# A change to a kernel

A Trainium2 kernel in raw Bass. Each change is traced through the code before it is run; then its result is given, and at the end why.

## The inputs

From the reference program:

~~~python
kernel_name = 'mk_hybrid_d1_jaxref_r8_02cb15'
~~~

The reference program's inputs, by name, type and shape:

~~~text
L0_attn_a_x: float32 [2, 1024, 256]
L0_attn_a_w_qkv: float32 [256, 288]
L0_attn_a_b_qkv: float32 [288]
L0_attn_a_w_fc: float32 [256, 256]
L0_attn_a_b_fc: float32 [256]
L0_attn_b_Wq: float32 [256, 256]
L0_attn_b_Wk: float32 [256, 256]
L0_attn_b_Wv: float32 [256, 256]
L0_attn_b_Wo: float32 [256, 256]
L0_ffn_w12: float32 [8, 256, 256]
L0_ffn_w3: float32 [8, 256, 128]
L0_ffn_router_w: float32 [8, 256]
L0_ffn_expert_bias: float32 [8]
L0_ffn_sw1: float32 [1024, 256]
L0_ffn_sw2: float32 [1024, 256]
L0_ffn_sw3: float32 [256, 1024]
~~~

## The kernel

This version passes the check below. Parts that the changes do not touch are left out, as marked.

~~~python
from contextlib import ExitStack
import numpy as np
import concourse.bass as bass
from concourse import mybir
F32 = mybir.dt.float32
F32R = mybir.dt.float32r
BF16 = mybir.dt.bfloat16
U16 = mybir.dt.uint16
U32 = mybir.dt.uint32
ACT = mybir.ActivationFunctionType
ALU = mybir.AluOpType
AX = mybir.AxisListType
NB, N, E = 2, 1024, 256
H, D = 16, 16
P = 128
T = NB * N
TT = T // P
CH = 512
NCH = T // CH
TC = CH // P
KE = E // P
G = H // 4
STEPS = NB * G
QT = N // P
HALF = QT // 2
NEXP = 8
SHARED = 8
UNITS = SHARED + NEXP
FS = SHARED * NCH
RING = 3
# ... lines 31 to 36 stand in the diff
ROUTE_BEHIND = {0: (0, 1), 1: (2, 3), 2: (4, 5), 6: (6,), 7: (7,)}
FIND_BEHIND = {3: (0, 1), 4: (2, 3), 5: (4, 5)}
FIND = 9
EXPERT_BEHIND = {4: 6, 6: 7}
COMBINE_BEHIND = {e: 2 for e in range(19, 32)}
WIDTH = 3 * E
ROUTE = 2 * TT + 32
EPS = 1e-5
NEG = -1e30
ROWS = 96
ALIBI = 6
# ... lines 48 to 50 left out
SBANKS = 3
KM_BANKS = (0, 1, 2)
SU_BANKS = (3, 6, 7)
def score_units():
    units = []
    for qt in range(QT):
        if qt >= HALF:
            units += [(qt, 0, j, 1, CH, False) for j in range(4)]
        width = P * (qt % HALF + 1)
        share = min(4, CH // width)
        units += [(qt, qt // HALF, j, share, width, True) for j in range(0, 4, share)]
    return units
SU = score_units()
NSU = len(SU) + 1
QUADS = [(kt, part) for kt in range(QT) for part in range(kt // HALF, 2)]
PIECES = 4 * len(QUADS)
LAST_QUAD = (QUADS.index((HALF - 1, 0)), QUADS.index((QT - 1, 1)))
def queries(q):
    kt, part = QUADS[q]
    return max(CH * part, P * kt), CH * (part + 1)
def last_quad(S, q):
    kt, part = QUADS[q]
    same = [n for n, (k, a) in enumerate(QUADS) if a == part and k % 2 == kt % 2]
    at = same.index(q)
    n = len(QUADS) * S + same[at - 1] - (len(QUADS) if at == 0 else 0)
    return n if n >= 0 else None
def units_behind_pieces(lead):
    work = np.array([queries(n // 4)[1] - queries(n // 4)[0] + P for n in range(PIECES)], float)
    at = np.append(0, np.arange(STEPS)[:, None] + np.cumsum(work)[None, :] / work.sum())
    cost = np.array([share * width + P for _, _, _, share, width, _ in SU] + [4 * CH], float)
    through = np.cumsum(cost) / cost.sum()
    behind = [[] for _ in at]
    n = 0
    for s in range(1, STEPS):
# ... lines 85 to 90 left out
FC_BEHIND = {10 + 3 * t: t for t in range(QT)}
PV_LAG = 2
PV_BEHIND = 1
INVERT_AT, DIVIDE_AT = (3, 21), (14, 34)
QKV = [[("kv", 0), ("q", 0), ("q", 1)],
       [("q", 0), ("q", 1), ("k", 0), ("k", 1), ("v", 0), ("v", 1)]]
SPLIT = [3, 4]
PBUFS = 6
def qkv_index(l, c, m):
    return (l and NCH * len(QKV[0])) + len(QKV[l]) * c + m
def split_index(l, c, m):
# ... lines 102 to 107 stand in the diff
def split_product(pe, out, terms):
    for n, (lh, ll, rh, rl) in enumerate(terms):
        pe.matmul(out, lh, rh, start=n == 0, stop=False)
        pe.matmul(out, ll, rh, start=False, stop=False)
        last = pe.matmul(out, lh, rl, start=False, stop=n == len(terms) - 1)
    return last
def program(nc, x, w_a, b_a, fc_a, b_fc, w_b, fc_b, w_units, router, ebias, iota, consts, slopes, krows, out):
    x_v = x.rearrange("b (t p) e -> p (b t) e", p=P)
    out_v = out.rearrange("b (t p) e -> p (b t) e", p=P)
    w_a_v = w_a.rearrange("(k p) m -> p k m", p=P)
    w_b_v = w_b.rearrange("(k p) m -> p k m", p=P)
    router_v = router.rearrange("(k p) m -> p k m", p=P)
    q_parts = [nc.dram_tensor(f"q_parts{l}", (NB, 3, D, H, N), BF16).ap() for l in range(2)]
    inverses = nc.dram_tensor("inverses", (2 * STEPS, 2, 4, CH), F32).ap()
    k_parts = [nc.dram_tensor(f"k_parts{l}", (NB, 3, D, (1, H)[l], N), BF16).ap() for l in range(2)]
    rows = nc.dram_tensor("rows", (T, E), F32).ap()
    outs = nc.dram_tensor("outs", (SLOTS, E), F32).ap()
    rows_v = rows.rearrange("(t p) e -> p t e", p=P)
    outs_v = outs.rearrange("(i a p) e -> i p a e", a=2, p=P)
    with ExitStack() as ctx:
        def sb(name, shape, dt):
            return ctx.enter_context(nc.sbuf_tensor(name, shape, dt))
        def sem(name):
            return ctx.enter_context(nc.semaphore(name))
        xs = sb("xs", [P, TT, E], F32)
        st = sb("st", [P, TT, 6], F32)
        mv = sb("mv", [P, TT, 2], F32)
        ve = sb("ve", [P, TT], F32)
        rstd = sb("rstd", [P, TT], F32)
        zero = sb("zero", [P, 1], F32)
        mhalf = sb("mhalf", [P, TC], F32)
        cst = sb("cst", [P, 5, P], F32)
        before_it, all_ones = cst[:, 3, :], cst[:, 4, :]
        ident = cst[:, 0, :]
        cstb = sb("cstb", [P, 3, P], BF16)
        identb, mask_q, mask_k = cstb[:, 0, :], cstb[:, 1, :], cstb[:, 2, :]
        bias_a = sb("bias_a", [P, 3], F32)
        wp_h, wp_l = (sb(f"wp_{n}", [P, KE, 768], F32R) for n in "hl")
        wfc = sb("wfc", [P, G // 2, E], F32)
        bias_fc = sb("bias_fc", [P, E], F32)
        rt_h, rt_l = (sb(f"rt_{n}", [P, KE, P], F32R) for n in "hl")
        ebb = sb("ebb", [P, NEXP], F32)
        steps_in = sb("steps_in", [P, NEXP + TT + 2 * SPAIRS + P + 1], F32)
        iota8, tile_starts, tile_nos = steps_in[:, 0:NEXP], steps_in[:, NEXP:NEXP + TT], steps_in[:, NEXP + TT:NEXP + TT + 2 * SPAIRS]
        columns, own_row = steps_in[:, NEXP + TT + 2 * SPAIRS:-1], steps_in[:, -1:]
        share = sb("share", [P, 2, TT], F32)
        posf = sb("posf", [P, 2, TT], F32)
        pos = sb("pos", [P, 2, TT], U32)
        pos_part = sb("pos_part", [P, 2, 2 * TT], U32)
        pos_partf = sb("pos_partf", [P, 2, 2 * TT], F32)
        source_f = sb("source_f", [P, 2 * SPAIRS], F32)
        source = sb("source", [P, 2 * SPAIRS], U32)
        tail = sb("tail", [P, 2 * SPAIRS, NEXP], F32)
        owner = sb("owner", [P, 2, 2 * SPAIRS], F32)
        offset = sb("offset", [P, 2 * SPAIRS], U32)
        mc = sb("mc", [P, 2, 4, QT], F32)
        mab = sb("mab", [P, 2, 2, 4, HALF], F32)
        nmx = sb("nmx", [32, 2, 3, P], BF16)
        nmr = sb("nmr", [32, P], F32)
        sums = sb("sums", [32, 2, 2, CH // 8], F32)
        kb = 1024
        size = [32 * kb, 32 * kb, 48 * kb, 32 * kb, 8 * kb, 4 * kb, 6 * kb]
        base = [((nc.sbuf_base + 63) // 64) * 64]
        for n in size:
            base.append(base[-1] + n)
        ctx.enter_context(nc.sbuf_tensor("arena", [P, base[-1] - nc.sbuf_base], mybir.dt.uint8))
        def region(r, plan):
            at, found = base[r], []
            for name, shape, dt in plan:
                found.append(nc.alloc_sbuf_tensor_at(name, shape, dt, offset=at))
                at += int(np.prod(shape[1:])) * (2 if dt == BF16 else 4)
            assert at <= base[r] + size[r], (name, at - base[r])
            return found
        (pt,) = region(0, [("pt", [P, 2, 4, N], F32)])
        xt_h, xt_l = region(0, [(f"xt_{n}", [P, KE, T], F32R) for n in "hl"])
        ot, inv = region(1, [("ot", [P, G // 2, T], F32), ("inv", [P, 2, N], F32)])
        yb, yr, hml = region(1, [("yb", [P, 2, CH], F32), ("yr", [P, 2, CH], F32), ("hml", [P, PBUFS, 3, CH], BF16)])
        (wexp_raw,) = region(1, [("wexp_raw", [P, NEXP * WIDTH], F32)])
        (wexp_l,) = region(1, [("wexp_l", [P, NEXP * WIDTH], F32R)])
        at = base[1] + 24 * kb
# ... lines 188 to 195 left out
        qs, ks = region(2, [(f"{n}s", [P, SBANKS, 4, N], BF16) for n in "qk"])
        (wu,) = region(2, [("wu", [P, RING, 2, WIDTH], F32R)])
        (wu_raw,) = region(2, [("wu_raw", [P, RING, 2, WIDTH], F32)])
        hf, sg = (nc.alloc_sbuf_tensor_at(n, [P, 2, CH], F32, offset=base[2] + (18 + 4 * m) * kb)
                  for m, n in enumerate(("hf", "sg")))
        hh, hl = (nc.alloc_sbuf_tensor_at(n, [P, 2, CH], F32R, offset=base[2] + (26 + 4 * m) * kb)
                  for m, n in enumerate(("hh", "hl")))
        rows_out = nc.alloc_sbuf_tensor_at("rows_out", [P, 3, 2, E], F32, offset=base[2] + 34 * kb)
        in_tile = nc.alloc_sbuf_tensor_at("in_tile", [P, 2 * TT, P], BF16, offset=base[2] + 40 * kb)
        xn2 = nc.alloc_sbuf_tensor_at("xn2", [P, 2, TC, E], F32, offset=base[2] + 34 * kb)
        back = nc.alloc_sbuf_tensor_at("back", [P, GBUFS, E], F32, offset=base[2] + 34 * kb)
# ... lines 207 to 209 left out
        at_tile = nc.alloc_sbuf_tensor_at("at_tile", [P, 2 * TT, 2, 2 * SPAIRS], BF16, offset=base[3] + 24 * kb)
        is_tile = nc.alloc_sbuf_tensor_at("is_tile", [P, 2 * TT, 2 * SPAIRS], BF16, offset=base[3] + 29 * kb)
        sg8 = nc.alloc_sbuf_tensor_at("sg8", [NEXP, NCH, CH], F32, offset=base[3] + 24 * kb)
# ... lines 213 to 220 left out
        su_ps = [ctx.enter_context(nc.psum_tensor(f"su_ps{n}", [P, CH], F32)) for n in range(2)]
        bank = [st_ps[0][:, 0:CH], st_ps[0][:, CH:N], st_ps[1][:, 0:CH], st_ps[1][:, CH:N],
                o_ps[:, 0:CH], o_ps[:, CH:N], su_ps[0][:, :], su_ps[1][:, :]]
        x_in = [sem(f"x_in{c}") for c in range(NCH)]
        bias_in, router_in, inv_zeroed, bias_added = (sem(n) for n in ("bias_in", "router_in", "inv_zeroed", "bias_added"))
        const_in, wraw_in, wfc_in, unit_in = sem("const_in"), sem("wraw_in"), sem("wfc_in"), [sem(f"unit_in{n}") for n in range(RING)]
        const_ready, w_split, ones_set = sem("const_ready"), sem("w_split"), sem("ones_set")
        early_split, unit_high_done, unit_low_done, exp_split, exp_high_done, exp_low_done = (
            sem(n) for n in ("early_split", "unit_high_done", "unit_low_done", "exp_split", "exp_high_done", "exp_low_done"))
        wexp_in, vp_set = [sem(f"wexp_in{e}") for e in range(NEXP)], sem("vp_set")
        rows_kept, find_step, found, found_used, source_done = (
            sem(n) for n in ("rows_kept", "find_step", "found", "found_used", "source_done"))
        rank_done, rank_used, pos_done, owner_done = sem("rank_done"), sem("rank_used"), sem("pos_done"), sem("owner_done")
        rows_arrived, outs_out = [sem(f"rows_arrived{n}") for n in range(RPAIRS)], [sem(f"outs_out{n}") for n in range(3)]
        rtr_done, rxh_done, rxl_done, rup_done, rsilu_done, rh_done, rht_done, rhh_done, rhl_done, rdown_done, ry_done = (
            sem(n) for n in ("rtr_done", "rxh_done", "rxl_done", "rup_done", "rsilu_done", "rh_done", "rht_done",
                             "rhh_done", "rhl_done", "rdown_done", "ry_done"))
        back_in, combined, shared_added = [sem(f"back_in{n}") for n in range(GBUFS)], sem("combined"), sem("shared_added")
        ln_stats, ln_aggr, ln_var, ln_rstd, xn_done = (sem(n) for n in ("ln_stats", "ln_aggr", "ln_var", "ln_rstd", "xn_done"))
        tr_done, xth_done, xtl_done = sem("tr_done"), sem("xth_done"), sem("xtl_done")
        qkv_done, evac_done, vt_done, vc_done = sem("qkv_done"), sem("evac_done"), sem("vt_done"), sem("vc_done")
        high_done, rest_done, mid_done, parts_done = (sem(n) for n in ("high_done", "rest_done", "mid_done", "parts_done"))
        parts_out = [sem(f"parts_out{n}") for n in range(PBUFS)]
        stk_in = [sem(f"stk_in{n}") for n in range(SBANKS)]
        max_in = [sem(f"max_in{n}") for n in range(SBANKS)]
        keys_in = [sem("keys_in0"), sem("keys_in1")]
# ... lines 247 to 253 stand in the diff
            sem(n) for n in ("rt_done", "sig_done", "rtt_done", "rt_used", "rt_step"))
        g_ready, u_ready, silu_done, h_done, hh_done, hl_done, down_done = (
            sem(n) for n in ("g_ready", "u_ready", "silu_done", "h_done", "hh_done", "hl_done", "down_done"))
        out_sent = sem("out_sent")
        def step_no(l, s):
            return STEPS * l + s
        def stk_count(l, s):
            before, own = turns(l, s)
            return 16 * (TERMS * before + (TERMS, 2 * TERMS + 1)[l] * own)
        def max_count(l, s):
            before, own = turns(l, s)
# ... lines 265 to 271 left out
        def unit_turn(f, n):
            return divmod(2 * SHARED * f + n, RING)
        def place(e):
            pair, r = divmod(e, 2 * SHARED)
# ... lines 276 to 280 left out
        block = ctx.enter_context(nc.Block())
        @block.sync
        def _(sp):
            for c in range(NCH):
                sp.dma_start(xs[:, TC * c:TC * c + TC, :], x_v[:, TC * c:TC * c + TC, :]).then_inc(x_in[c], 16)
                if c == 0:
                    sp.dma_start(cst[:, :, :], consts).then_inc(const_in, 16)
# ... lines 288 to 295 left out
            def send_parts(l, c):
                for m in range(SPLIT[l]):
# ... lines 298 to 301 left out
                    b, late = divmod(c, NCH // NB)
                    dst = parts[l][b].rearrange("t d h n -> (d h) t n")
                    rows = D if kind == "kv" else P
                    sp.dma_start(dst[rows * mt:rows * mt + rows, :, CH * late:CH * late + CH],
                                 hml[0:rows, n % PBUFS, :, :]).then_inc(parts_out[n % PBUFS], 16)
            def load_stack(l, s):
                b, g = divmod(s, G)
                for term, (pq, pk) in enumerate(PRODUCTS):
                    rows = slice(D * term, D * term + D)
                    sp.dma_start(qs[rows, s, :, :], q_parts[l][b, pq, :, 4 * g:4 * g + 4, :]).then_inc(stk_in[s], 16)
                    if l:
                        sp.dma_start(ks[rows, s, :, :], k_parts[l][b, pk, :, 4 * g:4 * g + 4, :]).then_inc(stk_in[s], 16)
                if l:
                    sp.dma_start(qs[ROWS:ROWS + ALIBI, s, :, :].bitcast(U16),
                                 slopes[:, 4 * g:4 * g + 4, :]).then_inc(stk_in[s], 16)
            def load_key_rows():
                sp.dma_start(ks[ROWS:ROWS + ALIBI + 3, :, :, :].rearrange("p r j n -> p (r j) n").bitcast(U16),
                             krows.unsqueeze(1).to_broadcast([ALIBI + 3, 4 * SBANKS, N])).then_inc(keys_in[0], 16)
            def load_keys(b):
                for term, (_, pk) in enumerate(PRODUCTS):
                    sp.dma_start(ks[D * term:D * term + D, b, 0, :], k_parts[0][b, pk, :, 0, :]).then_inc(keys_in[b], 16)
                sp.dma_start(ks[ROWS:ROWS + 3, b, 0, :].bitcast(U16), krows[ALIBI:, :]).then_inc(keys_in[b], 16)
            def send_maxima(l, s):
                r, S = s % SBANKS, step_no(l, s)
                sp.wait_ge(nm_done, S + 1)
                for part in range(3):
                    row = ROWS + l * ALIBI + part
                    sp.dma_start(qs[row:row + 1, r, :, :], nmx[:, S % 2, part, :]).then_inc(max_in[r], 16)
            def gather_sums(S, part):
                sp.wait_ge(ou_done, 2 * S + part + 1)
                sp.dma_start(sums[:, 0, part, :], ou[D * (1 - S % 2):P:32, CH * part:CH * part + CH]).then_inc(sums_in, 16)
            def spread_inverses(S, part):
# ... lines 334 to 336 left out
                if S % STEPS == 0 and part == 0:
                    sp.wait_ge(inv_zeroed, S // STEPS + 1)
                for j in range(4):
                    row = 32 * j + D * (S % 2)
                    sp.dma_start(inv[row:row + D, S % 2, CH * part:CH * part + CH],
                                 inverses[S, part, j].partition_broadcast(D)).then_inc(inv_in, 16)
            def attention(l):
# ... lines 344 to 347 left out
                for b in range(NB):
# ... lines 349 to 356 left out
                    else:
                        for s in range(1, SBANKS):
# ... lines 359 to 363 left out
                for s in range(STEPS):
                    S = step_no(l, s)
# ... lines 366 to 371 left out
                    if s + 1 < STEPS:
                        send_maxima(l, s + 1)
                S = step_no(l, STEPS - 1)
                spread_inverses(S, 0)
                sp.wait_ge(st_ready, PIECES * STEPS * (l + 1))
# ... lines 377 to 420 left out
        @block.gpsimd
        def _(pool):
            pool.memset(mhalf[:, :], -0.5).then_inc(ones_set, 1)
            pool.memset(zero[:, :], 0.0).then_inc(ones_set, 1)
            def rstds(p, first=0, end=NCH):
                for c in range(first, end):
                    t = slice(TC * c, TC * c + TC)
                    pool.wait_ge(ln_aggr, TT * p + TC * (c + 1))
                    pool.tensor_scalar(ve[:, t], mv[:, t, 1], EPS, None, ALU.add).then_inc(ln_var, 1)
                    pool.wait_ge(ln_var, NCH * p + c + 1)
                    pool.tensor_tensor(rstd[:, t], ve[:, t], mhalf[:, :], ALU.pow).then_inc(ln_rstd, 1)
            def last_parts(l):
                for y in range(split_index(l, 0, 0), split_index(l, NCH, 0)):
                    pool.wait_ge(mid_done, y + 1)
                    pool.tensor_tensor(hml[:, y % PBUFS, 2, :], yr[:, y % 2, :], hml[:, y % PBUFS, 1, :], ALU.subtract).then_inc(parts_done, 1)
            def zero_inverses(l):
# ... lines 437 to 445 stand in the diff
                if n:
                    pool.wait_ge(wraw_in, 16 * (n + 1))
                    pool.tensor_copy(hi, wraw[:, :, 0:m]).then_inc(w_split, 1)
                pool.wait_ge(w_split, 2 * n + 1)
                pool.tensor_tensor(lo, wraw[:, :, 0:m], hi.bitcast(F32), ALU.subtract).then_inc(w_split, 1)
            def split_unit(f, n):
                turn, r = unit_turn(f, n)
                pool.wait_ge(unit_in[r], 16 * (turn + 1))
                pool.tensor_copy(wu[:, r, 0, :], wu_raw[:, r, 1, :]).then_inc(early_split, 1)
                pool.wait_ge(early_split, 2 * (RING * f + n) + 1)
                pool.tensor_tensor(wu[:, r, 1, :], wu_raw[:, r, 1, :], wu[:, r, 0, :].bitcast(F32), ALU.subtract).then_inc(early_split, 1)
            def split_expert(f, e):
                cols = slice(WIDTH * e, WIDTH * e + WIDTH)
                if e == 0:
                    pool.wait_ge(pv_done, len(QUADS) * STEPS * (f + 1))
# ... lines 461 to 464 left out
            def fetch_rows(f):
                pool.wait_ge(rows_kept, 16 * NCH * (f + 1))
                pool.wait_ge(source_done, f + 1)
                for i in range(SPAIRS):
                    n = SPAIRS * f + i
                    if i >= RPAIRS:
                        pool.wait_ge(rtr_done, n - RPAIRS + 1)
                    for a in range(2):
                        pool.indirect_dma_start(rows_in[:, n % RPAIRS, a, :], None, rows, bass.IndirectOffsetOnAxis(
                            ap=source[:, 2 * i + a:2 * i + a + 1], axis=0)).then_inc(rows_arrived[n % RPAIRS], 16)
            def gather(f):
                for b, count in enumerate(outs_count(SPAIRS * (f + 1))):
                    pool.wait_ge(outs_out[b], count)
                for n in range(2 * TT):
                    t, j = divmod(n, 2)
                    wait(pool, combined, 2 * TT * f + n - GBUFS + 1)
# ... lines 481 to 487 stand in the diff
                split_unit(f, 2)
                for e in range(POOL_EXPERTS):
                    split_expert(f, e)
                fetch_rows(f)
                gather(f)
            pool.wait_ge(ones_set, 2)
            rstds(0, 0, 1)
            split_weights(0, wp_h[:, :, 0:3 * P], wp_l[:, :, 0:3 * P], 3 * P)
            rstds(0, 1)
            last_parts(0)
# ... lines 498 to 511 stand in the diff
            def transpose_chunk(p, c):
                pe.wait_ge(xn_done, TT * p + TC * (c + 1))
                for k in range(KE):
                    out_b, before = tr_bank(p, c, k)
                    if before is not None:
                        pe.wait_ge(xtl_done, KE * NCH * p + before + 1)
                    for t in range(TC):
                        last = pe.transpose(out_b[:, P * t:P * t + P], normal_rows(p, c)[:, t, P * k:P * k + P], ident)
                    last.then_inc(tr_done, 1)
            def qkv(l):
                transpose_chunk(2 * l, 0)
# ... lines 523 to 526 left out
                for c in range(NCH):
                    pe.wait_ge(xtl_done, KE * (NCH * 2 * l + c + 1))
                    tok = slice(CH * c, CH * c + CH)
                    for m, (kind, mt) in enumerate(QKV[l]):
# ... lines 531 to 535 left out
                        if kind == "v":
                            for t in range(2):
                                tt = TC * c + 2 * mt + t
                                ts = slice(P * tt, P * tt + P)
                                last = split_product(pe, out_b[:, E * t:E * t + E], [
                                    (xt_h[:, k, ts], xt_l[:, k, ts], wp_h[:, k, 2 * E:], wp_l[:, k, 2 * E:]) for k in range(KE)])
                        else:
                            col = P * (m if l == 0 else {"q": 0, "k": 2}[kind] + mt)
                            last = split_product(pe, out_b, [
                                (wp_h[:, k, col:col + P], wp_l[:, k, col:col + P], xt_h[:, k, tok], xt_l[:, k, tok])
                                for k in range(KE)])
                        last.then_inc(qkv_done, 1)
                    if l == 0:
                        n = qkv_index(l, c, 0)
                        pe.wait_ge(evac_done, n + 1)
                        for t in range(TC):
                            last = pe.transpose(bank[4 + n % 4][:, 32 * t:32 * t + 32],
                                                yb[0:32, split_index(l, c, 0) % 2, P * t:P * t + P], ident[0:32, 0:32])
                        last.then_inc(vt_done, 1)
                    if c + 2 < NCH:
                        transpose_chunk(2 * l, c + 2)
            def key_stack(l, s):
                return (lambda j: ks[:, s // G, 0, :]) if l == 0 else (lambda j: ks[:, s % SBANKS, j, :])
            def query_major(l, s, u):
                qt, half, j0, share, width, diagonal = SU[u]
                n = NSU * step_no(l, s) + u
                if u == 0:
                    pe.wait_ge(stk_in[s % SBANKS], stk_count(l, s))
                    if l == 0 and s == G:
# ... lines 565 to 567 left out
                rows = ROWS + l * ALIBI
                for a in range(share):
                    c0 = a * width
                    last = pe.matmul(out_b[:, c0:c0 + width], qs[0:rows, s % SBANKS, j0 + a, P * qt:P * qt + P],
                                     key_stack(l, s)(j0 + a)[0:rows, CH * half:CH * half + width],
                                     start=True, stop=not diagonal)
                    if diagonal:
                        last = pe.matmul(out_b[:, c0 + width - P:c0 + width], identb, mask_q, start=False, stop=True)
                last.then_inc(su_ready, 1)
            def transpose_maxima(l, s):
                S = step_no(l, s)
                n = NSU * S + NSU - 1
                pe.wait_ge(mc_done, S + 1)
                pe.wait_ge(su_used, n - len(SU_BANKS) + 1)
                pe.transpose(bank[SU_BANKS[n % len(SU_BANKS)]][0:32, 0:P], mc[:, S % 2, :, :].rearrange("p j t -> p (j t)"), ident).then_inc(su_ready, 1)
            def key_major(l, s, q, j):
                n = PIECES * step_no(l, s) + 4 * q + j
                if q == 0 and j == 0:
                    pe.wait_ge(max_in[s % SBANKS], max_count(l, s))
                wait(pe, p_ready, n - len(KM_BANKS) + 1)
# ... lines 588 to 594 stand in the diff
                    last = pe.matmul(bank[KM_BANKS[n % len(KM_BANKS)]][:, lo - CH * part:lo - CH * part + P], identb, mask_k, start=False, stop=True)
                last.then_inc(st_ready, 1)
            def values(l, s, q):
                S = step_no(l, s)
                b, g = divmod(s, G)
# ... lines 600 to 607 stand in the diff
                                     stop=kt == (QT if part else HALF) - 1)
                last.then_inc(pv_done, 1)
            def attention(l):
                pe.wait_ge(evac_done, qkv_index(l, NCH - 1, len(QKV[l]) - 1) + 1)
                if l == 0:
                    pe.wait_ge(vc_done, NCH)
                pe.wait_ge(keys_in[0], 16 * (TERMS + 1 + l))
                for u in range(NSU - 1):
                    query_major(l, 0, u)
                transpose_maxima(l, 0)
                for ahead, u in UNITS_BEFORE:
                    query_major(l, ahead, u)
                for n in range(PIECES * STEPS):
                    s, piece = divmod(n, PIECES)
                    q, j = divmod(piece, 4)
                    key_major(l, s, q, j)
                    if j == PV_BEHIND and n // 4 >= PV_LAG:
                        values(l, *divmod(n // 4 - PV_LAG, len(QUADS)))
# ... lines 626 to 630 left out
                    if s == STEPS - 1 and piece in FC_BEHIND:
                        output_projection(l, FC_BEHIND[piece])
                for q in range(len(QUADS) - PV_LAG, len(QUADS)):
                    values(l, STEPS - 1, q)
            def output_projection(l, tt):
                n, t = divmod(TT * l + tt, 2)
                if tt == 0:
                    pe.wait_ge(wfc_in, 16 * (l + 2))
                    pe.wait_ge(su_used, NSU * STEPS * (l + 1))
                if tt in (0, QT, QT + HALF):
                    pe.wait_ge(ot_done, 2 * STEPS * l + {0: 2 * G, QT: 2 * STEPS - 1, QT + HALF: 2 * STEPS}[tt])
                if t == 0 and tt >= 4:
                    pe.wait_ge(fc_added, n - 1)
                for i in range(G // 2):
                    last = pe.matmul(bank[6 + n % 2][:, E * t:E * t + E], ot[:, i, P * tt:P * tt + P], wfc[:, i, :],
                                     start=i == 0, stop=i == G // 2 - 1)
                if t:
                    last.then_inc(fc_done, 1)
            def route(f, c):
                if c == 0:
                    pe.wait_ge(w_split, 4)
                    pe.wait_ge(ou_done, 2 * STEPS * (f + 1))
# ... lines 653 to 655 left out
                tok = slice(CH * c, CH * c + CH)
                split_product(pe, bank[4 + c], [(rt_h[:, k, :], rt_l[:, k, :], xt_h[:, k, tok], xt_l[:, k, tok])
                                                for k in range(KE)]).then_inc(rt_done, 1)
            def transpose_scores(f, c):
                pe.wait_ge(sig_done, NCH * f + c + 1)
                for t in range(TC):
                    last = pe.transpose(bank[4 + c][:, NEXP * t:NEXP * t + NEXP], sg8[:, c, P * t:P * t + P], ident[0:NEXP, 0:NEXP])
                last.then_inc(rtt_done, 1)
            def between(l):
                p = 2 * l + 1
                for c in range(2):
                    transpose_chunk(p, c)
                    output_projection(l, QT + 2 * c)
                    output_projection(l, QT + 2 * c + 1)
# ... lines 670 to 673 left out
                for tt in range(QT + HALF, TT):
# ... lines 675 to 681 left out
            def up(f, e):
                s = FS * f + e
                u, c = place(e)
                _, r = unit_turn(f, e // 2)
                tok = slice(CH * c, CH * c + CH)
# ... lines 687 to 703 left out
            def down(f, e):
                s = FS * f + e
                u, c = place(e)
                _, r = unit_turn(f, e // 2)
# ... lines 708 to 714 left out
                for t in range(TC):
# ... lines 716 to 719 left out
                    for n, (left, right) in enumerate(terms):
                        last = pe.matmul(out_b, left, right, start=u == 0 and n == 0 and t % 2 == 0,
                                         stop=u == SHARED - 1 and n == 2, skip_group_check=True)
                last.then_inc(down_done, 1)
            def count_ranks(f):
# ... lines 725 to 727 left out
                pe.matmul(bank[2][:, 0:TT * NEXP], before_it, taken, start=True, stop=True)
                pe.matmul(bank[2][:, TT * NEXP:2 * TT * NEXP], all_ones, taken, start=True, stop=True).then_inc(rank_done, 1)
            def find_sources(f):
                pe.wait_ge(find_step, FIND * f + 8)
                wait(pe, h_done, FS * f + 6)
                for n in range(2 * TT):
                    last = pe.matmul(bank[2][:, 0:4 * SPAIRS], in_tile[:, n, :], at_tile[:, n, :, :].rearrange("p a h -> p (a h)"),
                                     start=n == 0, stop=n == 2 * TT - 1)
                last.then_inc(found, 1)
            def routed(f):
                at = {}
                def turn_rows(i):
# ... lines 740 to 745 left out
                    for a in range(2):
                        for k in range(KE):
                            last = pe.transpose(bank[n % 2][:, 2 * P * k + P * a:2 * P * k + P * a + P],
                                                rows_in[:, n % RPAIRS, a, P * k:P * k + P], ident)
                    last.then_inc(rtr_done, 1)
                def up_rows(i):
# ... lines 752 to 760 left out
                    for a in range(2):
                        ts = slice(P * a, P * a + P)
                        w = at[2 * i + a]
                        last = split_product(pe, bank[2 + n % 2][:, E * a:E * a + E], [
                            (rx_h[:, n % 2, k, ts], rx_l[:, n % 2, k, ts], wexp_h[:, bass.ds(w + E * k, E)], wexp_l[:, bass.ds(w + E * k, E)])
                            for k in range(KE)])
                    last.then_inc(rup_done, 1)
                def turn_hidden(i):
# ... lines 769 to 774 left out
                    for a in range(2):
                        last = pe.transpose(bank[4 + n % 2][:, P * a:P * a + P], rh[:, n % 2, a, :], ident)
                    last.then_inc(rht_done, 1)
                def down_rows(i):
# ... lines 779 to 784 left out
                    for a in range(2):
                        ts = slice(P * a, P * a + P)
                        w = at.pop(2 * i + a)
                        last = split_product(pe, bank[6 + n % 2][:, E * a:E * a + E], [
                            (rh_h[:, n % 2, ts], rh_l[:, n % 2, ts], wexp_h[:, bass.ds(w + 2 * E, E)], wexp_l[:, bass.ds(w + 2 * E, E)])])
                    last.then_inc(rdown_done, 1)
# ... lines 791 to 816 left out
            pe.wait_ge(const_ready, 3)
# ... lines 818 to 823 left out
        @block.scalar
        def _(act):
            def x_hi(p, c):
                for k in range(KE):
                    n = KE * (NCH * p + c) + k
                    act.wait_ge(tr_done, n + 1)
                    act.copy(xt_h[:, k, CH * c:CH * c + CH], tr_bank(p, c, k)[0]).then_inc(xth_done, 1)
            def qkv(l):
                x_hi(2 * l, 0)
                x_hi(2 * l, 1)
                for c in range(NCH):
                    for m, (kind, mt) in enumerate(QKV[l]):
# ... lines 836 to 838 left out
                        if kind == "v":
# ... lines 840 to 842 left out
                            for t in range(2):
                                for odd in range(2):
                                    dst = vp[:, tt + t, :, D * odd:D * odd + D].rearrange("p (g o j) d -> p g o j d", o=2, j=4)
                                    last = act.copy(dst[:, :, odd, :, :],
                                                    values[:, t, :, odd, :].rearrange("p g (j d) -> p g j d", d=D))
                            last.then_inc(evac_done, 1)
# ... lines 849 to 859 left out
            def load_stack(l, s, term):
                b, g = divmod(s, G)
                r = s % SBANKS
                rows = slice(D * term, D * term + D)
                pq, pk = PRODUCTS[term]
                if term == 0:
                    act.wait_ge(st_ready, PIECES * (step_no(l, s - SBANKS) + 1))
                act.dma_start(qs[rows, r, :, :], q_parts[l][b, pq, :, 4 * g:4 * g + 4, :]).then_inc(stk_in[r], 16)
                if l:
                    act.dma_start(ks[rows, r, :, :], k_parts[l][b, pk, :, 4 * g:4 * g + 4, :]).then_inc(stk_in[r], 16)
                if l and term == 0:
                    act.dma_start(qs[ROWS:ROWS + ALIBI, r, :, :].bitcast(U16),
                                  slopes[:, 4 * g:4 * g + 4, :]).then_inc(stk_in[r], 16)
            def attention(l):
                def take_output(S, part):
                    act.wait_ge(pv_done, len(QUADS) * S + 1 + LAST_QUAD[part])
                    wait(act, ot_done, 2 * S + part - 1)
                    act.copy(ou[:, CH * part:CH * part + CH], o_ps[:, CH * part:CH * part + CH]).then_inc(ou_done, 1)
                for s in range(STEPS):
                    S = step_no(l, s)
                    for n in range(PIECES):
                        q, j = divmod(n, 4)
                        kt, part = QUADS[q]
                        lo, hi = queries(q)
                        i = PIECES * S + n
                        act.wait_ge(st_ready, i + 1)
                        if last_quad(S, q) is not None:
                            act.wait_ge(pv_done, last_quad(S, q) + 1)
                        act.activation(pt[:, kt % 2, j, lo:hi], bank[KM_BANKS[i % len(KM_BANKS)]][:, lo - CH * part:hi - CH * part], ACT.Exp,
                                       scale=1 / np.sqrt(D)).then_inc(p_ready, 1)
                        if 1 <= s < STEPS - 2 and n in LOAD_BEHIND:
# ... lines 891 to 895 left out
                take_output(step_no(l, STEPS - 1), 1)
            def route(f, first, end):
                for c in range(first, end):
                    act.wait_ge(rt_done, NCH * f + c + 1)
                    act.activation(sg8[:, c, :], bank[4 + c][0:NEXP, :], ACT.Sigmoid).then_inc(sig_done, 1)
            def hidden(f, e):
# ... lines 902 to 907 left out
                act.copy(hh[:, e % 2, :], hf[:, e % 2, :]).then_inc(hh_done, 1)
            def routed(f):
                def rows_high(i):
# ... lines 911 to 913 left out
                    act.copy(rx_h[:, n % 2, :, :].rearrange("p k m -> p (k m)"), bank[n % 2]).then_inc(rxh_done, 1)
# ... lines 915 to 920 left out
                def hidden_high(i):
# ... lines 922 to 924 left out
                    act.copy(rh_h[:, n % 2, :], bank[4 + n % 2][:, 0:2 * P]).then_inc(rhh_done, 1)
                def take_rows(i):
# ... lines 927 to 929 left out
                    act.copy(rows_out[:, n % 3, :, :].rearrange("p a e -> p (a e)"), bank[6 + n % 2]).then_inc(ry_done, 1)
# ... lines 931 to 945 left out
            def unit_high(f, n):
                turn, r = unit_turn(f, n)
                act.wait_ge(unit_in[r], 16 * (turn + 1))
                act.copy(wu[:, r, 0, :], wu_raw[:, r, 1, :]).then_inc(unit_high_done, 1)
            def expert_high(f, e):
                cols = slice(WIDTH * e, WIDTH * e + WIDTH)
                act.wait_ge(wexp_in[e], 16 * (f + 1))
                act.copy(wexp_h[:, cols], wexp_raw[:, cols]).then_inc(exp_high_done, 1)
# ... lines 954 to 956 left out
                    expert_high(f, EXPERT_BEHIND[e])
                if e % 2 and RING <= (e + 3) // 2 < 2 * SHARED:
                    unit_high(f, (e + 3) // 2)
            def feed_forward(f):
                for e in range(2 * SHARED):
                    unit_item(f, e)
                routed(f)
                for e in range(2 * SHARED, FS):
                    unit_item(f, e)
            act.wait_ge(ones_set, 2)
            act.activation(vp[:, :, :, :].rearrange("p t h d -> p (t h d)"), mhalf[:, 0:1].to_broadcast([P, TT * H * 32]),
                           ACT.Identity, scale=-2.0).then_inc(ones_set, 1)
            act.wait_ge(const_in, 16)
            act.copy(cstb[:, :, :], cst[:, 0:3, :]).then_inc(const_ready, 1)
            act.wait_ge(const_ready, 1)
            act.copy(mc[:, 0, 0, 0:1], cst[:, 0, 0:1]).then_inc(const_ready, 2)
            act.wait_ge(wraw_in, 16)
            act.copy(wp_h[:, :, 0:3 * P], wraw[:, :, 0:3 * P]).then_inc(w_split, 1)
            act.wait_ge(bias_in, 16)
            for l in range(2):
                qkv(l)
                attention(l)
                for c in range(3):
                    x_hi(2 * l + 1, c)
                route(l, 0, 2)
                x_hi(2 * l + 1, 3)
                route(l, 2, NCH)
                feed_forward(l)
        @block.vector
        def _(dve):
# ... lines 987 to 1007 left out
            def lows(p, c):
                for k in range(KE):
                    n = KE * (NCH * p + c) + k
                    dve.wait_ge(xth_done, n + 1)
                    dve.tensor_tensor(xt_l[:, k, CH * c:CH * c + CH], tr_bank(p, c, k)[0],
                                      xt_h[:, k, CH * c:CH * c + CH].bitcast(F32), ALU.subtract).then_inc(xtl_done, 1)
# ... lines 1014 to 1050 left out
            def maximum(l, s, u):
                qt, half, j0, share, width, _ = SU[u]
                S = step_no(l, s)
# ... lines 1054 to 1061 left out
            def maxima_parts(l, s):
                S = step_no(l, s)
# ... lines 1064 to 1066 left out
                dve.tensor_tensor(mc[:, a, :, HALF:QT], mab[:, a, 0, :, :], mab[:, a, 1, :, :], ALU.max).then_inc(mc_done, 1)
# ... lines 1068 to 1079 left out
            def divide(l, s, part):
                b, g = divmod(s, G)
                n0 = N * b + CH * part
                half = slice(CH * part, CH * part + CH)
                dve.wait_ge(inv_in, 64 * (2 * step_no(l, s) + part + 1))
                own = ot[:, g // 2, n0:n0 + CH]
                if g % 2 == 0:
                    dve.tensor_tensor(own, ou[:, half], inv[:, 0, half], ALU.mult).then_inc(ot_done, 1)
                else:
                    n = 2 * (STEPS // 2 * l + s // 2) + part
                    dve.tensor_tensor(ou[:, half], ou[:, half], inv[:, 1, half], ALU.mult).then_inc(odd_done, 1)
                    dve.wait_ge(odd_done, n + 1)
                    dve.tensor_tensor(own, own, ou[:, half], ALU.add).then_inc(ot_done, 1)
            def attention(l):
# ... lines 1094 to 1096 left out
                for s in range(STEPS):
                    if s + 1 < STEPS:
                        for u in range(NSU - 1):
                            for part in range(2):
                                if s and u == INVERT_AT[part]:
                                    invert(step_no(l, s - 1), part)
# ... lines 1103 to 1106 left out
                invert(step_no(l, STEPS - 2), 0)
                divide(l, STEPS - 2, 0)
                invert(step_no(l, STEPS - 2), 1)
# ... lines 1110 to 1116 left out
            def between(l):
# ... lines 1118 to 1121 left out
                divide(l, STEPS - 2, 1)
# ... lines 1123 to 1127 left out
                invert(step_no(l, STEPS - 1), 0)
                divide(l, STEPS - 1, 0)
                lows(p, 0)
                add_projection(l, 4)
                invert(step_no(l, STEPS - 1), 1)
# ... lines 1133 to 1136 left out
                divide(l, STEPS - 1, 1)
# ... lines 1138 to 1146 left out
            def route(f, stage):
# ... lines 1148 to 1176 left out
                if stage == 3:
# ... lines 1178 to 1181 left out
                    dve.tensor_tensor_scan(cum[:, :, :].rearrange("p e t -> p (e t)"), all_ones, filled[:, :, :].rearrange("p e t -> p (e t)"),
# ... lines 1183 to 1189 left out
                if stage == 4:
# ... lines 1191 to 1194 left out
                    dve.tensor_tensor_scan(few[:, 3, :], all_ones[:, 0:NEXP], few[:, 2, :], 0.0, ALU.mult, ALU.add).then_inc(rt_step, 1)
# ... lines 1196 to 1203 left out
                if stage == 5:
# ... lines 1205 to 1212 left out
                    dve.tensor_tensor(tail[:, :, :], tile_nos.unsqueeze(2).to_broadcast([P, 2 * SPAIRS, NEXP]),
                                      few[:, 3, :].unsqueeze(1).to_broadcast([P, 2 * SPAIRS, NEXP]), ALU.is_ge).then_inc(rt_step, 1)
# ... lines 1215 to 1246 left out
            def find(f, stage):
# ... lines 1248 to 1261 left out
                if stage == 2:
                    dve.wait_ge(find_step, done + 4)
                    dve.tensor_scalar(at_tile[:, :, 0, :], is_tile[:, :, :], own_row, None, ALU.mult).then_inc(find_step, 1)
                    for j in range(2):
                        half = slice(TT * j, TT * j + TT)
                        last = dve.tensor_tensor(at_tile[:, half, 1, :], is_tile[:, half, :],
                                                 tile_nos[:, 0:TT].unsqueeze(2).to_broadcast([P, TT, 2 * SPAIRS]), ALU.mult)
                    last.then_inc(find_step, 1)
                if stage in (3, 4):
                    if stage == 3:
                        dve.wait_ge(rows_kept, 16 * NCH * (f + 1))
                    for n in range(TT * (stage - 3), TT * (stage - 2), TT // 2):
                        part = [P, TT // 2, P]
                        last = dve.tensor_tensor(in_tile[:, n:n + TT // 2, :], columns.unsqueeze(1).to_broadcast(part),
                                                 low[:, n:n + TT // 2].unsqueeze(2).to_broadcast(part), ALU.is_equal)
                    last.then_inc(find_step, 1)
# ... lines 1278 to 1285 left out
            def unit_low(f, n):
                _, r = unit_turn(f, n)
# ... lines 1288 to 1303 left out
            def add_shared(f, c):
                pair, r = divmod(c, 2)
# ... lines 1306 to 1308 left out
                for half in range(2):
                    t = TC * c + 2 * half
                    rows = xs[:, t:t + 2, :].rearrange("p t e -> p (t e)")
                    dve.tensor_tensor(rows, bank[4 + 2 * r + half], rows, ALU.add).then_inc(shared_added, 1)
            def combine(f, n):
                t, j = divmod(n, 2)
# ... lines 1315 to 1347 left out
            def feed_forward(f):
# ... lines 1349 to 1354 left out
                for e in range(2 * SHARED, FS):
                    unit_item(f, e)
                    for _ in range(COMBINE_BEHIND.get(e, 0)):
# ... lines 1358 to 1372 left out
            for l in range(2):
                qkv(l)
                attention(l)
                between(l)
                feed_forward(l)
def parts_of(a):
    found = []
    for _ in range(3):
        bits = a.astype(np.float32).view(np.uint32) & 0xFFFF0000
        found.append((bits >> 16).astype(np.uint16))
        a = a - bits.view(np.float32)
    return found
def shape_constants():
    p = np.arange(P)
    c = np.zeros((P, 5, P), np.float32)
    c[p, 0, p] = 1
    c[:, 1, :] = np.where(p[None, :] > p[:, None], NEG, 0)
    c[:, 2, :] = np.where(p[:, None] > p[None, :], NEG, 0)
    c[:, 3, :] = p[:, None] < p[None, :]
    c[:, 4, :] = 1
    slope = (0.5 ** (np.arange(1, H + 1, dtype=np.float32) * 8.0 / H)).astype(np.float32)
    s = np.stack(parts_of(4 * slope) * 2)
    slopes = np.ascontiguousarray(np.broadcast_to(s[:, :, None], (ALIBI, H, N)))
    n = np.arange(N, dtype=np.float32)
    high = parts_of(np.floor(n / 8) * 8)[0]
    low = parts_of(n % 8)[0]
    one = parts_of(np.ones(N, np.float32))[0]
    krows = np.stack([high] * 3 + [low] * 3 + [one] * 3)
    counts = np.concatenate([np.arange(NEXP), P * np.arange(TT), np.arange(2 * SPAIRS), np.arange(P)]).astype(np.float32)
    iota = np.concatenate([np.broadcast_to(counts, (P, len(counts))), p[:, None].astype(np.float32)], 1)
    return c, slopes, krows, iota
def kernel(**inputs):
    import concourse.bacc as bacc
    from concourse.bass_utils import run_bass_kernel_spmd
    def get(name):
        return np.asarray(inputs["L0_" + name])
# ... lines 1409 to 1411 left out
    w_a = np.concatenate([w_qkv[:, E:], w_qkv[:, :P - 2 * D], by_dim(w_qkv[:, :E])], 1)
    b_a = np.concatenate([b_qkv[E:], b_qkv[:P - 2 * D], by_dim(b_qkv[:E])]).reshape(3, P).T
    def fc_rows(w):
        return w.reshape(G // 2, 2, 4, D, E).transpose(2, 1, 3, 0, 4).reshape(P, G // 2, E)
    fc_a, fc_b = fc_rows(get("attn_a_w_fc")), fc_rows(get("attn_b_Wo").T)
    w_b = np.concatenate([by_dim(get("attn_b_Wq").T), by_dim(get("attn_b_Wk").T), get("attn_b_Wv").T], 1)
    router = np.zeros((E, P), np.float32)
    router[:, :NEXP] = get("ffn_router_w").T
    def unit_weights(gate, upw, down):
        def rows(w):
            return w.T.reshape(KE, P, P).transpose(1, 0, 2).reshape(P, E)
        return np.concatenate([rows(gate), rows(upw), down.T], 1)
    def expert_weights(w12, w3):
        return np.concatenate([w12.T.reshape(KE, P, E).transpose(1, 0, 2).reshape(P, KE * E), w3.T], 1)
# ... lines 1426 to 1429 left out
    arrays = {
        "x": get("attn_a_x"), "w_a": w_a, "b_a": b_a, "fc_a": fc_a, "b_fc": get("attn_a_b_fc"), "w_b": w_b, "fc_b": fc_b,
        "w_units": np.stack(units), "router": router, "ebias": get("ffn_expert_bias"), "iota": iota,
# ... lines 1433 to 1435 left out
    arrays = {f"{k}_dram": np.ascontiguousarray(v) for k, v in arrays.items()}
# ... lines 1437 to 1441 left out
~~~

## The check

Each version is built for the chip and then run in the instruction-level simulator with its race detector on. The run must end, and the outputs must be finite and agree with the reference within bounds. A version can fail by a data race, a semaphore race, a deadlock, NaN or inf, wrong values, a read of memory that it has not written, or a refusal by the build. The simulator fills memory that was never written with NaN and refuses most reads of bytes that still belong to an earlier tile.

## Change 1, to the kernel above

~~~diff
--- before.py
+++ after.py
@@ -31,6 +31,7 @@
 SPAIRS = (2 * T // P + NEXP) // 2
 SLOTS = 2 * SPAIRS * P
 GBUFS = 8
+ROOTS_AT = 5
 RPAIRS = 4
 POOL_EXPERTS = 6
 LATE = 2 * SHARED - RING
@@ -102,6 +103,10 @@
     return (l and NCH * SPLIT[0]) + SPLIT[l] * c + m
 def turns(l, s):
     return (l and len(range(s % SBANKS, STEPS, SBANKS))), s // SBANKS + 1
+def masks_after(l, s):
+    return l == 0 or s % G > 0
+def mask_turn(l, s):
+    return sum(masks_after(*divmod(n, STEPS)) for n in range(STEPS * l + s))
 def wait(eng, sem, count):
     if not isinstance(count, int) or count > 0:
         eng.wait_ge(sem, count)
@@ -247,7 +252,7 @@
         su_ready, su_used, mc_done, nm_step, nm_done = (sem(n) for n in ("su_ready", "su_used", "mc_done", "nm_step", "nm_done"))
         st_ready, p_ready, pv_done, ou_done, inv_done, ot_done = (
             sem(n) for n in ("st_ready", "p_ready", "pv_done", "ou_done", "inv_done", "ot_done"))
-        odd_done = sem("odd_done")
+        odd_done, masked = sem("odd_done"), sem("masked")
         sums_in, inv_out, inv_in = sem("sums_in"), sem("inv_out"), sem("inv_in")
         fc_done, fc_added = sem("fc_done"), sem("fc_added")
         rt_done, sig_done, rtt_done, rt_used, rt_step = (
@@ -437,9 +442,22 @@
                 for n in range(PBUFS):
                     pool.wait_ge(parts_out[n], batch_parts_out(l, NB - 1, n))
                 pool.memset(inv[:, :, :], 0.0).then_inc(inv_zeroed, 1)
-            def add_bias():
+            def mask_exponentials(l, s):
+                S = step_no(l, s)
+                for q in range(len(QUADS)) if masks_after(l, s) else ():
+                    kt, _ = QUADS[q]
+                    lo, _ = queries(q)
+                    if lo == P * kt:
+                        block = pt[:, kt % 2, :, lo:lo + P]
+                        pool.wait_ge(p_ready, PIECES * S + 4 * q + 4)
+                        pool.affine_select(block, block, [[0, 4], [1, P]], ALU.is_ge, 0.0, base=0, channel_multiplier=-1).then_inc(masked, 1)
+                        if S == 1:
+                            add_bias(2 * kt, 2 * kt + 2)
+                        if s == STEPS - 1 and kt == ROOTS_AT:
+                            rstds(2 * l + 1, 0, 1)
+            def add_bias(first, end):
                 pool.wait_ge(wfc_in, 32)
-                for t in range(TT):
+                for t in range(first, end):
                     pool.wait_ge(xn_done, t + 1)
                     pool.tensor_tensor(xs[:, t, :], xs[:, t, :], bias_fc[:, :], ALU.add).then_inc(bias_added, 1)
             def split_weights(n, hi, lo, m):
@@ -481,7 +499,7 @@
                     pool.indirect_dma_start(back[:, n % GBUFS, :], None, outs,
                                             bass.IndirectOffsetOnAxis(ap=pos[:, j, t:t + 1], axis=0)).then_inc(back_in[n % GBUFS], 16)
             def feed_forward(f):
-                rstds(2 * f + 1, 0, 2)
+                rstds(2 * f + 1, 1, 2)
                 split_unit(f, 0)
                 split_unit(f, 1)
                 rstds(2 * f + 1, 2)
@@ -498,14 +516,18 @@
             zero_inverses(0)
             split_weights(1, rt_h[:, :, :], rt_l[:, :, :], P)
             pool.wait_ge(qkv_done, NCH * len(QKV[0]))
+            mask_exponentials(0, 0)
             split_weights(2, wp_h[:, :, :], wp_l[:, :, :], 768)
-            add_bias()
+            for s in range(1, STEPS):
+                mask_exponentials(0, s)
             feed_forward(0)
             pool.wait_ge(rdown_done, SPAIRS)
             pool.memset(vp[:, :, :, :].rearrange("p t h d -> p (t h d)"), 1.0).then_inc(vp_set, 1)
             rstds(2)
             last_parts(1)
             zero_inverses(1)
+            for s in range(STEPS):
+                mask_exponentials(1, s)
             feed_forward(1)
         @block.tensor
         def _(pe):
@@ -588,7 +610,7 @@
                 rows = ROWS + l * ALIBI + 3
                 kt, part = QUADS[q]
                 lo, hi = queries(q)
-                diagonal = lo == P * kt
+                diagonal = lo == P * kt and not masks_after(l, s)
                 last = pe.matmul(bank[KM_BANKS[n % len(KM_BANKS)]][:, lo - CH * part:hi - CH * part], key_stack(l, s)(j)[0:rows, P * kt:P * kt + P],
                                  qs[0:rows, s % SBANKS, j, lo:hi], start=True, stop=not diagonal)
                 if diagonal:
@@ -600,8 +622,10 @@
                 kt, part = QUADS[q]
                 if kt == 0:
                     wait(pe, ou_done, 2 * S - 1 + part)
+                lo, hi = queries(q)
+                if lo == P * kt and masks_after(l, s):
+                    pe.wait_ge(masked, QT * mask_turn(l, s) + kt + 1)
                 pe.wait_ge(p_ready, PIECES * S + 4 * q + 4)
-                lo, hi = queries(q)
                 for j in range(4):
                     last = pe.matmul(o_ps[32 * j:32 * j + 32, lo:hi], vp[:, QT * b + kt, 4 * g + j if l else 4 * (g % 2), :],
                                      pt[:, kt % 2, j, lo:hi], start=kt == 0,
~~~

### Trace

1. Hunks in order.
- `ROOTS_AT = 5`: a Python constant.
- `masks_after`, `mask_turn`: choose the steps masked after the exponential and count them.
- `masked`: one new semaphore.
- `mask_exponentials`: Pool works in place on `pt`, waits on `p_ready`, increments `masked`, and calls ranged `add_bias` (`xs`, `bias_added`) and `rstds(2*l+1, 0, 1)` (`ve`, `rstd`, `ln_var`, `ln_rstd`).
- `feed_forward`: its first roots start at chunk 1.
- Pool's main order: masks around `split_weights(2)`, the single `add_bias()` removed.
- `key_major`: no mask matmul on masked steps. `values`: a new wait on `masked`, `lo, hi` moved up.

2. Constants. G=4, STEPS=8, QT=8, HALF=4. QUADS is (0,0),(0,1),(1,0),(1,1),(2,0),(2,1),(3,0),(3,1),(4,1),(5,1),(6,1),(7,1): 12 quads, PIECES=48. `lo == P * kt` holds at q=0,2,4,6,8,9,10,11. At (0,1) lo is 512 and not 0. So there is exactly one block per kt, in rising kt, 8 increments per masked step.

3. Do the counts of `masked` match? PE waits for `QT * mask_turn(l, s) + kt + 1`. At (0,0), kt=0 that is 1; at (0,7), kt=7 it is 64. At (1,1), mask_turn counts 8 steps of layer 0 and skips (1,0), so kt=0 waits for 65, Pool's next increment. At (1,5) the turns are 8+3=11, so 89; Pool's earlier masked steps are 11. Last: (1,7), kt=7 gives 13*8+8=112, the total of 14 steps. One engine increments, in one order, so no other increment meets a wait.

4. Is the mask the same triangle? `mask_k` is `p[:, None] > p[None, :]` set to NEG: key (partition) above query (column). `affine_select` with `[[0, 4], [1, P]]`, base 0, `channel_multiplier=-1`, `is_ge` keeps column - partition >= 0 and otherwise puts 0.0. The block starts at `lo` = 128*kt, where both indices start equal, and j has step 0. Same triangle; 0 is what exp(NEG) gives.

5. Operand legality. `pt` is `[P, 2, 4, N]` F32 in SBUF; the view is [128, 4, 128], partition on dim 0. No PSUM operand, as the Trainium skill's GPSIMD page requires. Input and output are the identical view. The name `block` in `mask_exponentials` is local to that function and does not disturb `@block.tensor`.

6. Can the unmasked exponential be inf? The maxima still come from `query_major`, which masks, so future keys may exceed the maximum. In layer 0 there is no position term and only scaled scores differ. In layer 1 the position term is slope times key index: head 0 has slope 0.707, times 127 about 90, beyond what fp32 exp holds (about 88.7). Heads 0 to 3 are the g=0 steps, and `s % G > 0` keeps the PE mask there. Head 4 has 0.177*127, about 22, which is finite. A select also discards the large value rather than multiplying it. The exclusion line covers the dangerous heads; the score spread itself depends on inputs not printed.

7. Is the `pt` block ordered against its writers and readers? ScalarE writes `pt[:, kt % 2, j, lo:hi]` and increments `p_ready`; Pool waits for `PIECES * S + 4 * q + 4`, all four j. PE's `values` waits on both `masked` and `p_ready`. The next writer of that slot, say q=4 (kt=2, part 0), waits `pv_done` past `last_quad` = q 0, whose matmul waited for the mask of kt=0. For q=0 of the next step, `same` is [0, 4] and the earlier quad is (2,0) of the former step, whose pv also follows its mask. Part 1 writes columns from 512, disjoint from a kt<4 block. The chain holds through PE.

8. `key_major`: when `diagonal` is False the first matmul has `start=True, stop=True` and carries the `st_ready` increment through `last`. On (1,0) and (1,4) the pair remains and no `masked` is expected. Both sides use the same predicate.

9. Pool's order in layer 0: could `mask_exponentials(0, 0)` before `split_weights(2)` starve something? That mask needs only step-0 exponentials. `split_weights(2)` writes `wp_h`, still after `qkv_done` at 12, and waits `wraw_in` for 48. Masks of step 1 now depend on that load. The lines in which sync loads that weight are left out; previously add_bias, needed by the projections of step 7, also sat behind it, so it cannot come after attention. Whether it could wait for a step after 0 is not shown.

10. `add_bias(2 * kt, 2 * kt + 2)` at S==1 for kt=0..7 covers t=0..15 once, in the old order. It waits for `wfc_in` at 32, the same count `output_projection(0, 0)` needs, and `xn_done` t+1, all reached in qkv. S is 9 at (1,1), so layer 1 does not repeat it. `bias_added` totals 16 before step 7's projections.

11. Can `rstds(2*l+1, 0, 1)` deadlock? It stands after the mask of kt=5 (q=9) in the last step and delays masks of kt=6 and 7. PE issues `values` for q=10 and 11 after the whole loop, since `range(len(QUADS) - PV_LAG, len(QUADS))`. Projections 0 to 7 are issued behind pieces 10..31 and need `ot_done` for batch 0 only. Hence everything PE gives for tokens 0..3 is issued before the stalled values.

12. Might VectorE reach chunk 0's `ln_aggr` only after part 1 of the last step? Its aggregation lines are left out, but `lows(p, 0)` is printed before `invert(step_no(l, STEPS - 1), 1)`. `lows` needs transposed chunk 0, thus `rstd` chunk 0, thus its aggregation. Before it stand at most `divide` of step 6 and part 0 of step 7. Part 0 needs `pv_done` through LAST_QUAD[0] = 6, issued in the loop. `spread_inverses(S, 0)` on sync precedes its final `st_ready` wait. No cycle through kt=6.

13. Root counts: chunk 0 then `rstds(2f+1, 1, 2)` then 2 on; `ln_var` waits `NCH * p + c + 1` remain consecutive. `rstds(2)` for p=2 still comes after p=1. Both l=0 and l=1 have masks at s=7, so chunk 0 is never skipped.

14. Reuse of region 0 by `xt_h`: ScalarE's `x_hi(2l+1, 0)` waits `tr_done`, from transposes behind the last values; the Trainium skill's TensorE page has matmuls completing in program order, and those values followed the last mask.

15. Weighing: no certain fault appears. The riskiest new access is Pool's in-place write of `pt`, closed by `pe.wait_ge(masked, QT * mask_turn(l, s) + kt + 1)` together with ScalarE's `pv_done` wait. Remaining doubt is a deadlock from the unseen weight load, then overflow. The forecast is a pass.

Verdict before the run: it passes the check (chance of passing: 82 in 100).

### Result

The version passed the check.

## Why change 1 passed

A near version produced NaN or inf:

~~~text
NonfiniteError: dt.float32@st_ps0_set:[[1024, 128], [1, 512]]_acted has 7 nonfinite elements, 0.01068115234375%
~~~

From that version to this one (the hunks that bear on the fault; 4 others are left out):

~~~diff
--- before.py
+++ after.py
@@ -104,4 +104,8 @@
 def turns(l, s):
     return (l and len(range(s % SBANKS, STEPS, SBANKS))), s // SBANKS + 1
+def masks_after(l, s):
+    return l == 0 or s % G > 0
+def mask_turn(l, s):
+    return sum(masks_after(*divmod(n, STEPS)) for n in range(STEPS * l + s))
 def wait(eng, sem, count):
     if not isinstance(count, int) or count > 0:
@@ -441,5 +445,5 @@
             def mask_exponentials(l, s):
                 S = step_no(l, s)
-                for q in range(len(QUADS)):
+                for q in range(len(QUADS)) if masks_after(l, s) else ():
                     kt, _ = QUADS[q]
                     lo, _ = queries(q)
@@ -607,6 +611,10 @@
                 kt, part = QUADS[q]
                 lo, hi = queries(q)
-                pe.matmul(bank[KM_BANKS[n % len(KM_BANKS)]][:, lo - CH * part:hi - CH * part], key_stack(l, s)(j)[0:rows, P * kt:P * kt + P],
-                          qs[0:rows, s % SBANKS, j, lo:hi], start=True, stop=True).then_inc(st_ready, 1)
+                diagonal = lo == P * kt and not masks_after(l, s)
+                last = pe.matmul(bank[KM_BANKS[n % len(KM_BANKS)]][:, lo - CH * part:hi - CH * part], key_stack(l, s)(j)[0:rows, P * kt:P * kt + P],
+                                 qs[0:rows, s % SBANKS, j, lo:hi], start=True, stop=not diagonal)
+                if diagonal:
+                    last = pe.matmul(bank[KM_BANKS[n % len(KM_BANKS)]][:, lo - CH * part:lo - CH * part + P], identb, mask_k, start=False, stop=True)
+                last.then_inc(st_ready, 1)
             def values(l, s, q):
                 S = step_no(l, s)
~~~

The change could most easily have broken where the causal mask moved behind the exponential. The row maximum from `query_major` still leaves future keys out, so `ACT.Exp` now sees scores above it.

In layer 1 the position term adds slope times key index. By `0.5 ** (np.arange(1, H + 1, ...) * 8.0 / H)`, head 0 has slope 0.7071, and the farthest future key of a diagonal block lies 127 ahead. That is about 89.8, past the fp32 exponential limit of about 88.7. Head 1 reaches only 63.5 and head 4 about 22.5, before the content scores.

`return l == 0 or s % G > 0` keeps the steps (1,0) and (1,4), which hold heads 0 to 3, on the PE mask. `key_major` still adds `mask_k` there, so the argument is about -1e30 before ScalarE reads it.

The near version masked every step after the exponential and had no such matmul. Its message reports 7 nonfinite elements of 65536 in the activation result from `st_ps0`. This is likely head 0's first piece, although the message names no step or head.

The deciding rule is fp32 range, from the code's numbers; the finiteness check comes from the message. `affine_select` would have replaced those values later, but the check stops at the exponential. A chip run of the near version is not run.

The trace in hindsight. Step 6 decided it: head 0's 0.707 times 127 exceeds 88.7, and `s % G > 0` leaves heads 0 to 3 to the PE mask. The near version's nonfinite activation fits exactly that. Steps 3 and 7 closed the `masked` counts (65, 89, 112) and the `pt` chain; both recount correctly.



Step 9 rested on left-out lines for the sync engine's weight load, and step 12 on left-out aggregation lines; the pass settles both for the simulator, with no deadlock. Step 6 also left the content-score spread open; the pass settles it for these inputs only. The trace named no second fault.

To carry over. When a causal mask moves from before an exponential to after it while the subtracted maximum still excludes masked entries, bound the largest masked argument per head, position slope included, against the fp32 exponential limit. Keep the earlier mask where the bound fails.
